# A change to a kernel

A Trainium2 kernel in raw Bass. Each change is traced through the code before it is run; then its result is given, and at the end why.

## The inputs

The reference program's inputs, by name, type and shape:

~~~text
x: float32 [32, 128, 128]
ctx_1024: float32 [32, 128, 128]
mask_BxSxS2_bf0: bool [32, 128, 128]
L0_attn_wq: float32 [1024, 128]
L0_attn_bq: float32 [1024]
L0_attn_wk: float32 [1024, 128]
L0_attn_bk: float32 [1024]
L0_attn_wv: float32 [1024, 128]
L0_attn_bv: float32 [1024]
L0_attn_wo: float32 [128, 1024]
L0_attn_bo: float32 [128]
L0_xattn_Wq: float32 [128, 128]
L0_xattn_bq: float32 [128]
L0_xattn_Wk: float32 [128, 128]
L0_xattn_bk: float32 [128]
L0_xattn_Wv: float32 [128, 128]
L0_xattn_bv: float32 [128]
L0_xattn_Wo: float32 [128, 128]
L0_xattn_bo: float32 [128]
L0_ffn_gamma: float32 [128]
L0_ffn_beta: float32 [128]
L0_ffn_Wr: float32 [128, 8]
L0_ffn_br: float32 [8]
L0_ffn_W1: float32 [8, 128, 512]
L0_ffn_b1: float32 [8, 512]
L0_ffn_W2: float32 [8, 512, 128]
L0_ffn_b2: float32 [8, 128]
L1_xattn_wq: float32 [128, 128]
L1_xattn_bq: float32 [128]
L1_xattn_wk: float32 [128, 128]
L1_xattn_bk: float32 [128]
L1_xattn_wv: float32 [128, 128]
L1_xattn_bv: float32 [128]
L1_xattn_wo: float32 [128, 128]
L1_xattn_bo: float32 [128]
L1_ffn_Wg: float32 [128, 16]
L1_ffn_bg: float32 [16]
L1_ffn_W1: float32 [16, 128, 512]
L1_ffn_b1: float32 [16, 512]
L1_ffn_W2: float32 [16, 512, 128]
L1_ffn_b2: float32 [16, 128]
~~~

## The kernel

This version passes the check below. Parts that the changes do not touch are left out, as marked.

~~~python
import concourse.bass as bass
from concourse import mybir
from contextlib import ExitStack
from dataclasses import dataclass
F32 = mybir.dt.float32
F16 = mybir.dt.float16
BF16 = mybir.dt.bfloat16
U32 = mybir.dt.uint32
I32 = mybir.dt.int32
U8 = mybir.dt.uint8
ALU = mybir.AluOpType
ACT = mybir.ActivationFunctionType
AX = mybir.AxisListType
P = 128
B = 32
S = 128
D = 128
H = 16
QUAD = 4
NQUAD = B // QUAD
UNITS = 4
HU = H // UNITS
LN_EPS = 1e-5
E0, E1 = 8, 16
F = 512
CAP1 = S * B // E1
WIDE = 256
TILES0 = 2 * S * B // WIDE + E0
RW = D + 2
SLOTS0 = E0 * S * B + (TILES0 - 2 * S * B // WIDE) * WIDE
SLOTS1 = E1 * CAP1
NSPLIT = 2
def hold(eng, s, value, held):
    eng.wait_ge(s, value)
    if not isinstance(value, int):
        eng.sem_inc(held, 1)
def release_semaphores(nc, sems):
    nc.clear_and_free_semaphores(sems)
    nc.all_engine_barrier()
@dataclass
class Mixture:
# ... lines 42 to 44 left out
    slots: object
    results: object
# ... lines 47 to 49 left out
    normed: bool
    early: int = 8
    ring: int = B
    rows: object = None
    w1h: object = None
    w1l: object = None
    w2h: object = None
    w2l: object = None
    b1p: object = None
    c2p: object = None
# ... lines 60 to 65 stand in the diff
def shared_mixture(nc, ctx, tag, w, k, slots, results, experts, top, tiles, normed):
    m = Mixture(tag=tag, w=w, k=k, slots=slots, results=results, E=experts, top=top, tiles=tiles, normed=normed)
    def sb(name, shape, dt=F32):
        return ctx.enter_context(nc.sbuf_tensor(f"{tag}_{name}", shape, dt))
    E = experts
    m.ring = 20 if normed else B
    m.rows = sb("rows", [P, top, m.ring, RW])
    m.w1h, m.w1l = sb("w1h", [P, m.early * F], F16), sb("w1l", [P, m.early * F], F16)
    m.w2h, m.w2l = sb("w2h", [P, m.early * F], F16), sb("w2l", [P, m.early * F], F16)
    m.b1p, m.c2p = sb("b1p", [P, E * F], F16), sb("c2p", [P, E * D], F16)
# ... lines 76 to 81 stand in the diff
    NU = B * UNITS
    ITEMS = ("ctxT", "k0", "k1", "k2", "k3", "xT", "q0", "q1", "q2", "q3", "v")
    NI = len(ITEMS)
    ITEM_SLOT = (-18, -17, -16, -14, -13, -11, -10, -8, -7, -5, -4)
    LOWS = NI - 1
    LA = 3
    NB = 4
    NXO = 4
    E, top, normed, planned, rows, RING = mix.E, mix.top, mix.normed, mix.planned, mix.rows, mix.ring
    mw, NSLOT = mix.w, mix.slots.shape[0]
    GROUPS = ((0, 8), (8, 8), (16, 4), (20, 4), (24, 4), (28, 4))
    NGRP, GMAX = len(GROUPS), 8
    TURN, LOGIT, RANK = (26, 29, 36) if normed else (23, 26, 33)
    APART = 4 // top
    REGION = S * B if planned else CAP1
# ... lines 97 to 100 left out
    NT, STEPS = mix.tiles, S * B // WIDE
    NF = F // P
    sems = []
    with ExitStack() as ctx:
        def sb(name, shape, dt=F32):
            return ctx.enter_context(nc.sbuf_tensor(f"{tag}_{name}", shape, dt))
        def many(name, count, shape, dt=F32):
            return [sb(f"{name}{i}", shape, dt) for i in range(count)]
        def sem(name):
            sems.append(nc.alloc_semaphore(f"{tag}_{name}"))
            return sems[-1]
        ident, identb = sb("ident", [P, P]), sb("identb", [P, P], BF16)
# ... lines 113 to 117 left out
        bias, low_rows, low_bias = sb("bias", [P, 2, UNITS]), sb("low_rows", [P, 2]), sb("low_bias", [P, 2, UNITS])
        vbias, vbias_b = sb("vbias", [P, 1]), sb("vbias_b", [P, P])
        obias, obias_v = sb("obias", [P, D]), sb("obias_v", [P, D])
        expo = sb("expo", [P, 2 * QUAD])
# ... lines 122 to 126 left out
        xh, xl, ch, cl = (sb(a, [P, QUAD * S], F16) for a in ("xh", "xl", "ch", "cl"))
        high = many("high", 2, [P, QUAD * S], F16)
        q = many("q", 2, [P, UNITS, QUAD * S], F16)
        krows = sb("krows", [P, UNITS, QUAD, S], F16)
        kblock = many("kblock", 2, [P, UNITS, QUAD, HU, S], F16)
# ... lines 132 to 134 left out
        turned = many("turned", 2, [P, UNITS * P])
# ... lines 136 to 138 left out
        NR = 2 if normed else 1
        mv = many("mv", 2, [P, QUAD, 2])
        rstd, nmr = many("rstd", 2, [P, NR, QUAD]), many("nmr", 2, [P, NR, QUAD])
        veps, nmean = sb("veps", [P, NR, QUAD]), sb("nmean", [P, 1, QUAD])
# ... lines 143 to 146 left out
        ids = sb("ids", [P, top, B], U32)
        rowsT = sb("rowsT", [P, QUAD * S])
# ... lines 149 to 159 left out
        send = sb("send", [P, B, top], U32)
# ... lines 161 to 163 left out
        if normed:
# ... lines 165 to 171 left out
        if planned:
            ebase, ebase_b = sb("ebase", [P, 1, E]), sb("ebase_b", [P, GMAX, E], BF16)
            steps, tile_no = sb("steps", [P, 1, STEPS]), sb("tile_no", [P, NT])
# ... lines 175 to 179 left out
        def ps(name):
            return ctx.enter_context(nc.psum_tensor(f"{tag}_{name}", [P, 512], F32))
# ... lines 182 to 185 left out
        s_ident, s_const, s_late = sem("const_ident"), sem("const_bias"), sem("const_late")
# ... lines 187 to 194 left out
        s_S, s_max, s_ST, s_exp = sem("scores_ps"), sem("max_done"), sem("scoresT_ps"), sem("exp_done")
# ... lines 196 to 198 left out
        s_oz, s_obh, s_obl, s_y, s_st, s_mv = (sem("obias_zero"), sem("obias_high"), sem("obias_low"), sem("y_sum"),
                                               sem("stats"), sem("variance"))
        s_half, s_rstd, s_ln = sem("rstd_half"), sem("rstd"), sem("ln_done")
        s_out = [sem(f"x_out{i}") for i in range(NXO)]
        s_rconst, s_rlate, s_k = sem("route_const"), sem("route_const_late"), sem("dve_step")
# ... lines 204 to 210 left out
        s_c, s_crow, s_c2h, s_c2l, s_c2p = (sem("const_ps"), sem("const_row"), sem("const_high"), sem("const_low"),
# ... lines 212 to 251 left out
        def wait(eng, s, value):
            if value > 0:
                eng.wait_ge(s, value)
# ... lines 255 to 268 left out
        def _(sp):
            def load(buf, sems_, frm, n):
                i = n % len(buf)
                sp.dma_start(buf[i][:], frm[QUAD * n:QUAD * n + QUAD].rearrange("b t d -> t b d")).then_inc(sems_[i], 16)
# ... lines 273 to 278 left out
            sp.dma_start(ident[:], k["ident"]).then_inc(s_ident, 16)
            load_weights("k")
            sp.dma_start(bias[:], w["bias"]).then_inc(s_const, 16)
            sp.dma_start(low_rows[:], k["low_rows"]).then_inc(s_const, 16)
# ... lines 283 to 286 left out
            for to, frm in ((identb[:], k["ident4"][:, 0:P]), (vbias[:], w["vbias"]), (expo[:], k["expo8"]),
                            (obias[:], w["obias"].partition_broadcast(P))):
                sp.dma_start(to, frm).then_inc(s_late, 16)
# ... lines 290 to 299 left out
            for t in range(FIRST, END):
# ... lines 301 to 318 left out
                if n is not None and n + 3 < NQUAD:
                    sp.wait_ge(s_y, 4 * n + 4)
                    load(xin, s_xin, src, n + 3)
                if t == -3:
                    for to, frm in rfirst:
                        sp.dma_start(to, frm).then_inc(s_rconst, 16)
                    for to, frm in rlate:
                        sp.dma_start(to, frm).then_inc(s_rlate, 16)
# ... lines 327 to 340 left out
            if normed:
                for i in range(NXO):
                    sp.wait_ge(s_out[i], 16 * (B // NXO))
# ... lines 344 to 350 left out
        def _(pe):
# ... lines 352 to 359 left out
            def emptied(i):
                if i < 0:
                    return
                _, what, n = work[i]
# ... lines 364 to 373 left out
            def item(i, what, n):
# ... lines 375 to 424 left out
                else:
                    a, c = what[0], slice(int(what[1]) * P, (int(what[1]) + 1) * P)
                    hi, lo = (ch, cl) if a == "k" else (xh, xl)
                    mm = three(out[:], wh[a][:, c], wl[a][:, c], hi[:], lo[:])
                mm.then_inc(s_item, 1)
            def scores(u):
# ... lines 431 to 443 left out
                nc.tensor.matmul(out[:], q[n % 2][:, g, b * S:(b + 1) * S],
                                 kblock[n % 2][:, g, b, :, :].rearrange("p j t -> p (j t)"),
                                 start=not masked, stop=True, skip_group_check=True).then_inc(s_S, 1)
# ... lines 447 to 471 left out
            def turn_back(row):
# ... lines 473 to 475 left out
                wait(pe, s_y, row)
# ... lines 477 to 479 left out
            def turn_att(row):
                pe.wait_ge(s_att, row + 1)
                nc.tensor.transpose(msc[:, 0:P], att[row % 2][:].rearrange("p h d -> p (h d)"), ident[:]).then_inc(s_aT, 1)
# ... lines 483 to 489 left out
            def constant_products():
# ... lines 491 to 501 left out
                mm.then_inc(s_c, 1)
# ... lines 503 to 527 left out
        def _(act):
# ... lines 529 to 531 left out
            def item(i, what, n):
# ... lines 533 to 547 left out
                else:
# ... lines 549 to 552 left out
                    nc.scalar.activation(high[m % 2][:], bank(i)[:], ACT.Identity, bias=low_bias[:, a, g:g + 1],
                                         scale=low_rows[:, a:a + 1]).then_inc(s_high, 1)
            def exp(u):
                act.wait_ge(s_ST, u + 1)
                wait(act, s_AV, u - 2)
                nc.scalar.activation(pt[u % 3][:], stp[u % 2][:], ACT.Exp, scale=scale).then_inc(s_exp, 1)
            def attended(row):
                act.wait_ge(s_AV, UNITS * (row + 1))
                wait(act, s_T4, row - 1)
                nc.scalar.copy(turned[row % 2][:], avp[:]).then_inc(s_ev, 1)
# ... lines 563 to 566 left out
            def norm(row):
                n, b = row // 4, row % 4
                act.wait_ge(s_rstd, n + 1)
                if normed:
                    wait(act, s_out[row % NXO], 16 * (row // NXO))
                    to = xout[row % NXO][:, 0, :]
                else:
                    to = rows[:, 0, row, 0:D]
                nc.scalar.activation(to, ysum[n % 2][:, b, :], ACT.Identity, scale=rstd[n % 2][:, 0, b:b + 1],
                                     bias=nmr[n % 2][:, 0, b:b + 1]).then_inc(s_ln, 1)
            def renorm(row):
# ... lines 578 to 580 left out
                nc.scalar.activation(xkeep[n % 2][:, b, :], ysum[n % 2][:, b, :], ACT.Identity,
                                     scale=rstd[n % 2][:, 1, b:b + 1], bias=nmr[n % 2][:, 1, b:b + 1]).then_inc(s_renorm, 1)
            def mask(n):
                act.wait_ge(s_min[n % 2], 16 * (n // 2 + 1))
                wait(act, s_S, 16 * (n - 1))
# ... lines 586 to 651 left out
        def _(pool):
# ... lines 653 to 673 left out
            def roots(n):
                i = n % 2
                pool.wait_ge(s_mv, 4 * n + 4)
# ... lines 677 to 683 left out
                nc.gpsimd.tensor_scalar(nmean[:, 0, :], mean, -1.0, None, ALU.mult).then_inc(s_half, 1)
# ... lines 685 to 688 left out
                nc.gpsimd.tensor_tensor(nmr[i][:], nmean[:].to_broadcast([P, NR, QUAD]), rstd[i][:], ALU.mult).then_inc(s_rstd, 1)
# ... lines 690 to 726 left out
        def _(dve):
            steps_done = [0]
            def link(ins):
                steps_done[0] += 1
                ins.then_inc(s_k, 1)
                dve.wait_ge(s_k, steps_done[0])
# ... lines 733 to 735 left out
            def item(i, what, n):
# ... lines 737 to 746 left out
                if what in ("ctxT", "xT"):
                    hi, lo = (ch, cl) if what == "ctxT" else (xh, xl)
                    nc.vector.tensor_tensor(lo[:], bank(i)[:], hi[:], ALU.subtract).then_inc(s_low, 1)
# ... lines 750 to 760 left out
            def peak(u):
                dve.wait_ge(s_S, u + 1)
# ... lines 763 to 765 left out
            def divide(row):
# ... lines 767 to 772 left out
                nc.vector.tensor_tensor(att[i][:], got[:, :, 0:DH], recip[i][:].unsqueeze(2).to_broadcast([P, H, DH]),
                                        ALU.mult).then_inc(s_att, 1)
# ... lines 775 to 777 left out
            def add(row):
# ... lines 779 to 784 left out
                nc.vector.tensor_tensor(ysum[n % 2][:, b, :], msc[:, P:2 * P], xin[n % 3][:, b, :], ALU.add).then_inc(s_y, 1)
                dve.wait_ge(s_y, row + 1)
                nc.vector.bn_stats(stats[row % 2][:], ysum[n % 2][:, b, :]).then_inc(s_st, 1)
                dve.wait_ge(s_st, row + 1)
                wait(dve, s_rstd, n - 1)
                nc.vector.bn_aggr(mv[n % 2][:, b, :], stats[row % 2][:]).then_inc(s_mv, 1)
# ... lines 791 to 841 left out
            def gates(g):
# ... lines 843 to 848 left out
                else:
                    link(nc.vector.reciprocal(gate(0), total[:, 0:size]))
                    nc.vector.tensor_tensor(gate(1), prob[:, 0:size, E], gate(0), ALU.mult).then_inc(s_gate, 1)
            def place_of(g):
# ... lines 853 to 865 left out
                else:
                    nc.vector.tensor_tensor(r, got_ranks, hot[0][:, 0:size, :], ALU.mult).then_inc(s_rank, 1)
# ... lines 868 to 877 left out
            def b1_low():
                dve.wait_ge(s_b1h, 2 if normed else 1)
# ... lines 880 to 898 left out
            def constant_rows():
                dve.wait_ge(s_c, 1)
# ... lines 901 to 911 left out
            dve.wait_ge(s_const, 16 * 2)
# ... lines 913 to 970 left out
    release_semaphores(nc, sems)
def own_attention_pass(nc, tag, src, dst, w, k, unused_slots, sums):
    HC = H // 2
    NU = B * UNITS
    PIECES = 2 * HC
    NF, NV = NQUAD * PIECES, NQUAD * 2 * QUAD
    AHEAD = 14
    NAT = 6
    NR = 3
    NQS = 3
    NXO = 4
    NST = 3
    sems = []
    with ExitStack() as ctx:
        def sb(name, shape, dt=F32):
            return ctx.enter_context(nc.sbuf_tensor(f"{tag}_{name}", shape, dt))
        def many(name, count, shape, dt=F32):
            return [sb(f"{name}{i}", shape, dt) for i in range(count)]
        def sem(name):
            sems.append(nc.alloc_semaphore(f"{tag}_{name}"))
            return sems[-1]
        ident, identb = sb("ident", [P, P]), sb("identb", [P, P], BF16)
# ... lines 993 to 999 left out
        bias = sb("bias", [P, 2, HC])
        vbias, vbias_b = sb("vbias", [P, HC]), sb("vbias_b", [P, HC, P])
        obias, obias4 = sb("obias", [P, D]), sb("obias4", [P, QUAD, D])
        expo = sb("expo", [P, 2])
# ... lines 1004 to 1014 left out
        ysum, stats, mv = many("ysum", 2, [P, D]), many("stats", 2, [P, 6]), many("mv", 2, [P, 2])
        veps, rstd = many("veps", 2, [P, 1]), many("rstd", 2, [P, 1])
# ... lines 1017 to 1020 left out
        def ps(name):
            return ctx.enter_context(nc.psum_tensor(f"{tag}_{name}", [P, 512], F32))
# ... lines 1023 to 1026 left out
        s_c = [sem(f"const{i}") for i in range(3)]
# ... lines 1028 to 1036 left out
        s_S, s_max, s_exp, s_rec, s_norm = (sem("scores_ps"), sem("max_done"), sem("exp_done"),
                                            sem("reciprocal"), sem("p_normed"))
        s_T, s_PT, s_AV, s_att, s_O = (sem("p_turned_ps"), sem("p_turned"), sem("attended_ps"),
                                       sem("attended"), sem("out_ps"))
        s_y, s_st, s_mv, s_rstd, s_ln = sem("y_sum"), sem("stats"), sem("variance"), sem("rstd"), sem("ln_done")
# ... lines 1042 to 1063 left out
        def wait(eng, s, value):
            if value > 0:
                eng.wait_ge(s, value)
# ... lines 1067 to 1070 left out
        def _(sp):
# ... lines 1072 to 1077 left out
            for to, frm in consts:
                sp.dma_start(to, frm).then_inc(s_c[0], 16)
            sp.dma_start(stage[1][:], w["k"]).then_inc(s_stage[1], 16)
            consts = [(tables[1][0][:], k["cosk"]), (tables[1][1][:], k["sink"]), (vbias[:], w["vbias"])]
            for to, frm in consts:
                sp.dma_start(to, frm).then_inc(s_c[1], 16)
# ... lines 1084 to 1087 left out
            for to, frm in consts:
                sp.dma_start(to, frm).then_inc(s_c[2], 16)
            load_x(1)
            for t in range(FIRST, LAST):
# ... lines 1092 to 1098 left out
                if 0 <= t < len(fills):
                    if t == 0:
                        sp.wait_ge(s_blank, 2)
                    to, frm = fills[t]
                    sp.dma_start(to, frm[:]).then_inc(s_fill, 16)
# ... lines 1104 to 1117 left out
            for i in range(NXO):
                sp.wait_ge(s_out[i], 16 * (B // NXO))
            sp.wait_ge(s_fill, 16 * len(fills))
        @block.tensor
        def _(pe):
# ... lines 1123 to 1126 left out
            def turn_x(n, t):
                pe.wait_ge(s_xin[n % 2], 16 * (n // 2 + 1))
                if n == 0:
                    pe.wait_ge(s_c[0], 16 * 4)
                wait(pe, s_xlo, n)
                wait(pe, s_y, outs_before(t))
# ... lines 1133 to 1136 left out
            def scores(u):
                n, b, g = unit(u)
                if u == 0:
                    pe.wait_ge(s_c[2], 16 * 4)
# ... lines 1141 to 1152 left out
                mm.then_inc(s_S, 1)
            def turn_p(u):
# ... lines 1155 to 1158 left out
                mm.then_inc(s_T, 1)
# ... lines 1160 to 1169 left out
            def values(i, t):
# ... lines 1171 to 1173 left out
                wait(pe, s_y, outs_before(t))
# ... lines 1175 to 1189 left out
            def out(row, t):
# ... lines 1191 to 1193 left out
                wait(pe, s_y, row)
# ... lines 1195 to 1224 left out
        def _(act):
# ... lines 1226 to 1233 left out
            def turned(u):
                act.wait_ge(s_T, u + 1)
                wait(act, s_AV, u - 1)
                nc.scalar.copy(pt[u % 2][:], ptp[u % 2][:]).then_inc(s_PT, 1)
            def exps(u):
# ... lines 1239 to 1241 left out
                for j in range(HU):
                    ins = nc.scalar.activation(p[i][:, j, :], scp[i][:, j * P:(j + 1) * P], ACT.Exp, scale=1.0,
                                               bias=negmax[i][:, j:j + 1], accum_out=total[i][:, j:j + 1])
                ins.then_inc(s_exp, 1)
            def qk_high(f):
                n, c, a = f // PIECES, f % PIECES // 2, f % 2
                act.wait_ge(s_qk, f + 1)
                wait(act, s_S, 16 * (n - 2) + (8 if c < 4 else 16))
# ... lines 1250 to 1284 left out
        def _(pool):
            def norm(u):
                i = u % 2
                pool.wait_ge(s_rec, u + 1)
                wait(pool, s_T, u - 1)
                nc.gpsimd.tensor_tensor(pn[i][:], p[i][:], recip[i][:].unsqueeze(2).to_broadcast([P, HU, P]), ALU.mult)\
                    .then_inc(s_norm, 1)
# ... lines 1292 to 1297 left out
            def residual(n):
# ... lines 1299 to 1301 left out
                wait(pool, s_y, 4 * (n - 1))
                nc.gpsimd.tensor_tensor(xres[n % 2][:], xin[n % 2][:], obias4[:], ALU.add).then_inc(s_res, 1)
            def root(row):
                pool.wait_ge(s_mv, row + 1)
# ... lines 1306 to 1308 left out
                nc.gpsimd.tensor_scalar(veps[i][:], mv[i][:, 1:2], LN_EPS, None, ALU.add).then_inc(s_rstd, 1)
                pool.wait_ge(s_rstd, 2 * row + 1)
                nc.gpsimd.tensor_tensor(rstd[i][:], veps[i][:], expo[:, 0:1], ALU.pow).then_inc(s_rstd, 1)
            nc.gpsimd.memset(unused[:], 1.0).then_inc(s_blank, 1)
            nc.gpsimd.memset(zeros[:], 0.0).then_inc(s_blank, 1)
            pool.wait_ge(s_c[2], 16 * 4)
# ... lines 1315 to 1325 left out
        def _(dve):
# ... lines 1327 to 1337 left out
            def peak(u):
                i = u % 2
                dve.wait_ge(s_S, u + 1)
# ... lines 1341 to 1343 left out
            def rotate(f):
# ... lines 1345 to 1348 left out
                nc.vector.scalar_tensor_tensor(out=crossed[i][:], in0=prj[f % 2][:], scalar=bias[:, a, c:c + 1],
                                               in1=tables[a][1][:], op0=ALU.add, op1=ALU.mult).then_inc(s_sin, 1)
                nc.vector.scalar_tensor_tensor(out=straight[i][:], in0=prj[f % 2][:], scalar=bias[:, a, c:c + 1],
                                               in1=tables[a][0][:], op0=ALU.add, op1=ALU.mult).then_inc(s_rot, 1)
# ... lines 1353 to 1357 left out
            def add(row):
# ... lines 1359 to 1361 left out
                nc.vector.tensor_tensor(ysum[row % 2][:], msc[:, 0:D], xres[row // 4 % 2][:, row % 4, :], ALU.add).then_inc(s_y, 1)
                dve.wait_ge(s_y, row + 1)
                nc.vector.bn_stats(stats[row % 2][:], ysum[row % 2][:]).then_inc(s_st, 1)
                dve.wait_ge(s_st, row + 1)
                nc.vector.bn_aggr(mv[row % 2][:], stats[row % 2][:]).then_inc(s_mv, 1)
            def norm(row):
                dve.wait_ge(s_rstd, 2 * row + 2)
                wait(dve, s_out[row % NXO], 16 * (row // NXO))
                nc.vector.tensor_scalar(xout[row % NXO][:, 0, :], ysum[row % 2][:], mv[row % 2][:, 0:1], rstd[row % 2][:], ALU.subtract, ALU.mult)\
                    .then_inc(s_ln, 1)
            split(0)
            low(0)
            dve.wait_ge(s_c[0], 16 * 4)
            dve.wait_ge(s_c[1], 16 * 3)
# ... lines 1376 to 1379 left out
            for t in range(FIRST + 1, LAST + 4):
# ... lines 1381 to 1393 left out
                if t == -AHEAD + 1:
                    dve.wait_ge(s_c[2], 16 * 4)
# ... lines 1396 to 1398 left out
                if done is not None:
                    norm(done)
                if row is not None:
                    add(row)
    release_semaphores(nc, sems)
def expert_pass(nc, mix, src, dst):
    tag, w, k, slots, results = mix.tag, mix.w, mix.k, mix.slots, mix.results
    E, NF, NT, W, top, normed, planned = mix.E, F // P, mix.tiles, WIDE, mix.top, mix.normed, mix.planned
    NW = W // P
    NSLOT = slots.shape[0]
    NRES = top * S * B
    FIRST_LATE, NS = 2 * mix.early, 2 * E
    NX = 8
    NY = 4
    NST = 6
    NGOT = 3
    sems = []
    with ExitStack() as ctx:
        def sb(name, shape, dt=F32):
            return ctx.enter_context(nc.sbuf_tensor(f"{tag}x_{name}", shape, dt))
        def sem(name):
            sems.append(nc.alloc_semaphore(f"{tag}x_{name}"))
            return sems[-1]
        def many(name, count, shape, dt=F32):
            return [sb(f"{name}{i}", shape, dt) for i in range(count)]
        def ps(name):
            return ctx.enter_context(nc.psum_tensor(f"{tag}x_{name}", [P, 512], F32))
        def wait(eng, s, value):
            if value > 0:
                eng.wait_ge(s, value)
        ident, expo4 = sb("ident", [P, P]), sb("expo4", [P, QUAD])
# ... lines 1430 to 1438 left out
        yo = many("yo", NY, [P, NW, D])
        if not normed:
            got, out = many("got", NGOT, [P, top, QUAD, D]), many("out", 2, [P, QUAD, D])
            stats, mv = many("stats", 2, [P, QUAD, 6]), many("mv", 2, [P, QUAD, 2])
            veps, rstd, nmean, nmr = (many(a, 2, [P, QUAD]) for a in ("veps", "rstd", "nmean", "nmr"))
# ... lines 1444 to 1447 left out
        s_const, s_expo, s_fill = sem("const"), sem("expo"), sem("filled")
# ... lines 1449 to 1451 left out
        s_H, s_hh, s_hl, s_Y, s_y = sem("hidden_ps"), sem("hidden_high"), sem("hidden_low"), sem("out_ps"), sem("out_sb")
        s_o = [sem(f"results_out{i}") for i in range(NY)]
        s_pos = sem("by_position")
        s_got = [sem(f"fetched{i}") for i in range(NGOT)]
        s_add, s_mv2, s_r2, s_out, s_st = (sem("sum_step"), sem("sum_variance"), sem("sum_rstd"), sem("sum_normed"),
                                           [sem(f"stored{i}") for i in range(2)])
        block = ctx.enter_context(nc.Block())
        def late_piece(n):
            e, second = divmod(n, 2)
            c, to = slice(e * F, (e + 1) * F), slice((e - mix.early) * F, (e - mix.early + 1) * F)
            return (w["w2"][:, c], w2h[:, to], w2l[:, to]) if second else (w["w1"][:, c], w1h[:, to], w1l[:, to])
# ... lines 1463 to 1467 left out
        def _(sp):
# ... lines 1469 to 1475 left out
            def load(j):
                if j >= NX:
                    sp.wait_ge(s_o[(j - NX) % NY], 16 * NW * ((j - NX) // NY + 1))
                sp.dma_start(xg[j % NX][:], rows_of(j).rearrange("(a p) d -> p a d", p=P)).then_inc(s_in[j % NX], 16)
            def load_weights(n):
                i = n - FIRST_LATE
                wait(sp, s_wl, i - NST + 1)
                sp.dma_start(stage[i % NST][:], late_piece(n)[0]).then_inc(s_stage[i % NST], 16)
            sp.dma_start(ident[:], k["ident"]).then_inc(s_const, 16)
# ... lines 1485 to 1490 stand in the diff
                for n in range(FIRST_LATE + NST + 2 * (j - NX), min(FIRST_LATE + NST + 2 * (j - NX) + 2, NS)):
                    load_weights(n)
                load(j)
            if normed:
                for a in range(4):
                    sp.dma_start(mix.by_position[32 * a:32 * a + 32].rearrange("b n t d -> b n (t d)"),
                                 src.rearrange("b (n a t) d -> a b n (t d)", a=4, t=4)[a]).then_inc(s_pos, 16)
                sp.wait_ge(s_pos, 64)
# ... lines 1499 to 1504 stand in the diff
                for t in range(top):
                    r = t * S * B + 4 * n * S
                    sp.dma_start(got[n % NGOT][:, t, :, :], results[r:r + 4 * S, :].rearrange("(b s) d -> s b d", s=S))\
                      .then_inc(s_got[n % NGOT], 16)
            def store(n):
                sp.wait_ge(s_out, n + 1)
                sp.dma_start(dst[4 * n:4 * n + 4].rearrange("b t d -> t b d"), out[n % 2][:]).then_inc(s_st[n % 2], 16)
            for n in range(NGOT):
# ... lines 1513 to 1517 left out
            for i in range(2):
                sp.wait_ge(s_st[i], 16 * NQUAD // 2)
        @block.tensor
        def _(pe):
            def turn(j):
                pe.wait_ge(s_in[j % NX], 16 * (j // NX) + 16)
                wait(pe, s_xl, j)
                for a in range(NW):
                    mm = nc.tensor.transpose(pT[:, a * P:(a + 1) * P], xg[j % NX][:, a, 0:D], ident[:])
                mm.then_inc(s_turn, 1)
            def up(j, e):
# ... lines 1529 to 1533 left out
                w1h, w1l, _, _, at_e = weights_of(e)
# ... lines 1535 to 1543 left out
            def down(j, e):
                i = j % 2
                pe.wait_ge(s_hl, j + 1)
                wait(pe, s_y, j - 1)
                if not planned:
                    wait(pe, s_wl, 2 * j + 2 - FIRST_LATE)
                _, _, w2h, w2l, at_e = weights_of(e)
# ... lines 1551 to 1559 left out
                mm.then_inc(s_Y, 1)
# ... lines 1561 to 1567 left out
            pe.wait_ge(s_const, 16)
# ... lines 1569 to 1572 left out
            for j in range(NT):
                if j + 2 < NT:
                    turn(j + 2)
                if j + 1 < NT:
                    up(j + 1, e[j + 1])
                down(j, e[j])
                if j + 2 < NT:
                    e.append(expert_of(j + 2))
        @block.scalar
        def _(act):
# ... lines 1583 to 1590 left out
            def hidden(j):
                i = j % 2
                act.wait_ge(s_H, j + 1)
                wait(act, s_Y, j - 1)
                for t in range(NH):
                    ins = nc.scalar.activation(hh[i][:, t * 512:(t + 1) * 512], pH[i][t][:], ACT.Relu)
                ins.then_inc(s_hh, 1)
            tile(0)
            tile(1)
            hidden(0)
            for j in range(NT):
                if j + 2 < NT:
                    tile(j + 2)
                if j + 1 < NT:
# ... lines 1605 to 1610 stand in the diff
                if n >= 2:
                    act.wait_ge(s_st[i], 16 * (n // 2))
                for b in range(QUAD):
                    ins = nc.scalar.activation(out[i][:, b, :], got[n % NGOT][:, 0, b, :], ACT.Identity, scale=rstd[i][:, b:b + 1],
                                               bias=nmr[i][:, b:b + 1])
                ins.then_inc(s_out, 1)
            for n in range(0 if normed else NQUAD):
                finish(n)
        @block.gpsimd
        def _(pool):
            nc.gpsimd.memset(ones_w[:], 1.0).then_inc(s_fill, 1)
            def root(n):
# ... lines 1623 to 1626 left out
                nc.gpsimd.tensor_scalar(veps[i][:], mv[i][:, :, 1], LN_EPS, None, ALU.add).then_inc(s_r2, 1)
                nc.gpsimd.tensor_scalar(nmean[i][:], mv[i][:, :, 0], -1.0, None, ALU.mult).then_inc(s_r2, 1)
                pool.wait_ge(s_r2, 4 * n + 2)
                nc.gpsimd.tensor_tensor(rstd[i][:], veps[i][:], expo4[:], ALU.pow).then_inc(s_r2, 1)
                pool.wait_ge(s_r2, 4 * n + 3)
                nc.gpsimd.tensor_tensor(nmr[i][:], nmean[i][:], rstd[i][:], ALU.mult).then_inc(s_r2, 1)
            for j in range(NT):
                pool.wait_ge(s_y, j + 1)
                for a in range(NW):
                    pool.indirect_dma_start(results, bass.IndirectOffsetOnAxis(ap=xg[j % NX][:, a, D:D + 1].bitcast(U32), axis=0),
                                            yo[j % NY][:, a, :], None, bounds_check=NRES - 1,
                                            oob_is_err=False).then_inc(s_o[j % NY], 16)
            pool.wait_ge(s_expo, 16)
            for n in range(0 if normed else NQUAD):
                root(n)
        @block.vector
        def _(dve):
# ... lines 1644 to 1658 left out
            def result(j):
                dve.wait_ge(s_Y, j + 1)
                wait(dve, s_o[j % NY], 32 * (j // NY))
                for a in range(NW):
                    ins = nc.vector.tensor_scalar(yo[j % NY][:, a, :], pY[j % 2][:, a * D:(a + 1) * D],
                                                  xg[j % NX][:, a, D + 1:D + 2], None, ALU.mult)
                ins.then_inc(s_y, 1)
# ... lines 1666 to 1668 left out
            for j in range(NT):
                if j + 2 < NT:
                    tile(j + 2)
                if j + 1 < NT:
# ... lines 1673 to 1681 left out
            def combine(n):
# ... lines 1683 to 1686 left out
                then(nc.vector.scalar_tensor_tensor(out=y[:, 0, :, :], in0=before, scalar=1.0,
                                                    in1=y[:, 0, :, :], op0=ALU.mult, op1=ALU.add))
                for b in range(QUAD):
                    ins = nc.vector.bn_stats(stats[i][:, b, :], y[:, 0, b, :])
                then(ins)
                if n >= 2:
                    dve.wait_ge(s_r2, 4 * (n - 2) + 4)
                for b in range(QUAD):
                    ins = nc.vector.bn_aggr(mv[i][:, b, :], stats[i][:, b, :])
                ins.then_inc(s_mv2, 1)
# ... lines 1697 to 1703 stand in the diff
    sems = []
    with ExitStack() as ctx:
        def sb(name, shape, dt):
            return ctx.enter_context(nc.sbuf_tensor(f"{tag}_{name}", shape, dt))
        def sem(name):
            sems.append(nc.alloc_semaphore(f"{tag}_{name}"))
# ... lines 1710 to 1742 stand in the diff
        def skewed(stages):
            for n in range(NG + max(lag for lag, _ in stages)):
                for lag, f in stages:
                    if max(-lag, 0) <= n - lag < NG:
# ... lines 1747 to 1758 stand in the diff
            sp.wait_ge(s_st, 64 * NG)
        @block.tensor
        def _(pe):
            pe.wait_ge(s_c, 64)
            tile = lambda t: slice(t * P, (t + 1) * P)
            def turn(n, i):
                pe.wait_ge(s_x, n + 1)
                late(pe, s_Ts, n, 2)
                for t in range(TG):
                    mm = nc.tensor.transpose(xTp[i][:, tile(t)], x[:, n, t, :], ident[:])
                mm.then_inc(s_T, 1)
            def score(n, i):
                pe.wait_ge(s_Ts, n + 1)
                late(pe, s_e, n, 2)
                nc.tensor.matmul(sc[i][:], identb[:], blocks[:], start=True, stop=False, skip_group_check=True)
                for t in range(TG):
                    mm = nc.tensor.matmul(sc[i][:, tile(t)], xT[i][:, tile(t)], xT[i][:, tile(t)], start=False,
                                          stop=True, skip_group_check=True)
                mm.then_inc(s_S, 1)
            def turn_p(n, i):
                pe.wait_ge(s_e, n + 1)
                late(pe, s_Ps, n, 2)
                for t in range(TG):
                    mm = nc.tensor.transpose(pTp[i][:, tile(t)], p[i][:, tile(t)], ident[:])
                mm.then_inc(s_P, 1)
            def attend(n, i):
                pe.wait_ge(s_Ps, n + 1)
                late(pe, s_y, n, 2)
                for t in range(TG):
                    mm = nc.tensor.matmul(yp[i][:, tile(t)], pT[i][:, tile(t)], x[:, n, t, :], start=True, stop=True)
                mm.then_inc(s_Y, 1)
# ... lines 1790 to 1796 stand in the diff
                    ins = nc.scalar.activation(x[:, n, t, :], first[i][:, t, :], ACT.Identity, scale=rstd0[i][:, t:t + 1],
                                               bias=nmr0[i][:, t:t + 1])
                ins.then_inc(s_x, 1)
            def turned(n, i):
                act.wait_ge(s_T, n + 1)
                late(act, s_S, n, 2)
                nc.scalar.copy(xT[i][:], xTp[i][:]).then_inc(s_Ts, 1)
            def exp(n, i):
                act.wait_ge(s_b, n + 1)
                late(act, s_P, n, 2)
                late(act, s_y, n, 2)
                for t in range(TG):
                    c = slice(t * P, (t + 1) * P)
                    ins = nc.scalar.activation(p[i][:, c], sc[i][:, c], ACT.Exp, scale=scale, bias=bias[i][:, t:t + 1],
                                               accum_out=total[i][:, t:t + 1])
                ins.then_inc(s_e, 1)
            def p_turned(n, i):
# ... lines 1814 to 1820 stand in the diff
                for t in range(2):
                    pool.wait_ge(s_part[t][chunk_of(n)], 64)
                late(pool, s_mv0, n, 2)
                nc.gpsimd.tensor_tensor(pair[i][:], part[0][:, n], part[1][:, n], ALU.add).then_inc(s_pair, 1)
            def first_roots(n, i):
                pool.wait_ge(s_mv0, n + 1)
                late(pool, s_x, n, 2)
                nc.gpsimd.tensor_scalar(veps0[i][:], mv0[i][:, :, 1], LN_EPS, None, ALU.add)
                nc.gpsimd.tensor_scalar(nmean0[i][:], mv0[i][:, :, 0], -1.0, None, ALU.mult).then_inc(s_half0, 1)
                pool.wait_ge(s_half0, 2 * n + 1)
                nc.gpsimd.tensor_tensor(rstd0[i][:], veps0[i][:], expo[:], ALU.pow).then_inc(s_half0, 1)
                pool.wait_ge(s_half0, 2 * n + 2)
# ... lines 1833 to 1842 stand in the diff
        @block.vector
        def _(dve):
            steps = [0]
            def link(ins):
                steps[0] += 1
                ins.then_inc(s_k, 1)
                dve.wait_ge(s_k, steps[0])
            def add_first(n, i):
                dve.wait_ge(s_pair, n + 1)
                late(dve, s_x, n, 2)
                link(nc.vector.scalar_tensor_tensor(out=first[i][:], in0=x[:, n], scalar=2.0, in1=pair[i][:],
                                                    op0=ALU.mult, op1=ALU.add))
                for t in range(TG):
                    ins = nc.vector.bn_stats(stats0[i][:, t, :], first[i][:, t, :])
                link(ins)
                late(dve, s_r0, n, 2)
                for t in range(TG):
                    ins = nc.vector.bn_aggr(mv0[i][:, t, :], stats0[i][:, t, :])
                ins.then_inc(s_mv0, 1)
            def peak(n, i):
                dve.wait_ge(s_S, n + 1)
                late(dve, s_e, n, 2)
                link(nc.vector.tensor_reduce(top[i][:], sc[i][:].rearrange("p (t c) -> p t c", t=TG), AX.X, ALU.max))
# ... lines 1866 to 1872 stand in the diff
                                                         scalar=recip[i][:, t:t + 1], in1=x[:, n, t, :],
                                                         op0=ALU.mult, op1=ALU.add)
                ins.then_inc(s_y, 1)
                dve.wait_ge(s_y, n + 1)
                for t in range(TG):
                    ins = nc.vector.bn_stats(stats[i][:, t, :], y[i][:, t, :])
                link(ins)
                for t in range(TG):
# ... lines 1881 to 1888 stand in the diff
            skewed([(5, norm), (4, add), (2, peak), (0, add_first)])
    release_semaphores(nc, sems)
def decoder_kernel(nc, out, **a):
    k = {n[2:]: v for n, v in a.items() if n.startswith("c_")}
    def group(tag):
        return {n[len(tag):]: v for n, v in a.items() if n.startswith(tag)}
    def rows(name, shape=(B, S, D)):
        return nc.dram_tensor(name, shape, F32, kind="Internal").ap()
    x1, x2, x4 = (rows(f"after{i}") for i in (1, 2, 4))
    slots0, results0 = rows("slots0", (SLOTS0, RW)), rows("results0", (2 * S * B, D))
    slots1, results1 = rows("slots1", (SLOTS1, RW)), rows("results1", (S * B, D))
    cross = float(8) ** -0.5
    own_attention_pass(nc, "own", a["x"], x1, group("own_"), k, (slots0, slots1), results1)
    with ExitStack() as shared:
# ... lines 1903 to 1910 stand in the diff
        expert_pass(nc, mix, None, out)
def constants():
    import numpy as np
    bf = mybir.dt.np(BF16)
    c = {"ident": np.eye(P, dtype=np.float32), "ident4": np.tile(np.eye(P, dtype=bf), (1, QUAD))}
    c["causal4"] = np.tile(np.triu(np.full((P, P), -1e30, np.float32), 1), (1, QUAD)).astype(bf)
    dh = 64
    theta = np.float32(10000.0) ** (np.arange(0, dh, 2, dtype=np.float32) / np.float32(dh))
    freqs = np.arange(S, dtype=np.float32)[:, None] * (np.float32(1.0) / theta)[None, :]
# ... lines 1920 to 1922 left out
    for name, scale in (("q", np.float32(dh ** -0.5)), ("k", np.float32(1))):
        c[f"cos{name}"] = np.ascontiguousarray(np.tile(np.cos(emb).T.astype(np.float32) * scale, (2, QUAD)))
        c[f"sin{name}"] = np.ascontiguousarray(np.tile((np.sin(emb) * sign).T.astype(np.float32)[partner] * scale, (2, QUAD)))
    own = np.zeros((P, 2, HU, P), np.float32)
    cross = np.zeros((P, UNITS, HU, P), np.float32)
    for u in range(UNITS):
        for part in range(NSPLIT):
            for j in range(HU):
                own[32 * u + HU * part + j, u % 2, j, :] = 1
                cross[32 * u + HU * part + j, u, j, :] = 1
# ... lines 1933 to 1938 left out
    c["expo"] = np.full((P, 2), -0.5, np.float32)
    c["expo8"] = np.full((P, 2 * QUAD), -0.5, np.float32)
    c["expo4"] = np.full((P, QUAD), -0.5, np.float32)
# ... lines 1942 to 1945 left out
    c["region"] = np.tile(np.arange(16, dtype=np.float32) * (S * B), (P, 1))
    for n in (4, 8):
        c[f"keep{n}"] = np.tile((np.arange(16 * n) % n != 0).astype(np.float32), (P, 1))
    c["ids"] = (np.arange(2 * B, dtype=np.uint32)[None, :] * S + np.arange(P, dtype=np.uint32)[:, None]).astype(np.uint32)
    c["tile_at"] = np.tile(np.arange(TILES0, dtype=np.float32) * WIDE, (P, 1))
    c["steps"] = np.tile(np.arange(S * B // WIDE, dtype=np.float32) * WIDE, (P, 1))
    c["tile_no"] = np.tile(np.arange(TILES0, dtype=np.float32), (P, 1))
    at = np.arange(P) // B
    c["blocks"] = np.tile(np.where(at[:, None] == at[None, :], np.float32(0), np.float32(-1e30)).astype(bf), (1, 4))
    return c
def rows_own(t):
    import numpy as np
    out = np.zeros((P, 8) + t.shape[1:], t.dtype)
# ... lines 1959 to 1962 left out
def rows_cross(t):
    import numpy as np
    out = np.zeros((P, 4) + t.shape[1:], t.dtype)
# ... lines 1966 to 1970 left out
def attention_layout(own, wq, bq, wk, bk, wv, bv, wo, bo):
# ... lines 1972 to 1974 left out
    no = wo.shape[1] // P
# ... lines 1976 to 1978 left out
    r["bias"] = np.ascontiguousarray(np.stack([rows(bq), rows(bk)], axis=1))
    return r
def mixture_layout(w1, b1, w2, b2):
    import numpy as np
    e = w1.shape[0]
# ... lines 1984 to 1987 left out
def lay_out(inputs):
# ... lines 1989 to 1991 left out
    get = lambda tag, names: [f[f"{tag}_{n}"] for n in names]
# ... lines 1993 to 2001 left out
    arrays = {"x": f["x"], "ctx": f["ctx_1024"], "mask": f["mask_BxSxS2_bf0"]}
# ... lines 2003 to 2018 left out
~~~

## The check

Each version is built for the chip and then run in the instruction-level simulator with its race detector on. The run must end, and the outputs must be finite and agree with the reference within bounds. A version can fail by a data race, a semaphore race, a deadlock, NaN or inf, wrong values, a read of memory that it has not written, or a refusal by the build. The simulator fills memory that was never written with NaN and refuses most reads of bytes that still belong to an earlier tile.

## Change 1, to the kernel above

~~~diff
--- before.py
+++ after.py
@@ -60,6 +60,7 @@
     tile_expert: object = None
     tile_row: object = None
     by_position: object = None
+    closing: object = None
     @property
     def planned(self):
         return self.top == 2
@@ -76,6 +77,32 @@
     if m.planned:
         m.tile_expert, m.tile_row = sb("tile_expert", [P, tiles], I32), sb("tile_row", [P, tiles], I32)
     return m
+@dataclass
+class Closing:
+    ident: object
+    identb: object
+    blocks: object
+    expo: object
+    part: list
+    s_const: object
+    s_part: list
+    CHUNKS = ((0, 1), (1, 2), (2, 4), (4, 6), (6, 8))
+    def load_constants(self, eng, k):
+        for to, frm in ((self.expo, k["expo4"]), (self.ident, k["ident"]), (self.identb, k["ident4"][:, 0:P]),
+                        (self.blocks, k["blocks"])):
+            eng.dma_start(to[:], frm).then_inc(self.s_const, 16)
+    def load_parts(self, eng, t, results):
+        by_row = results.rearrange("(t b n a q) d -> t a b n (q d)", t=2, b=B, a=4, q=4)
+        for c, (lo, hi) in enumerate(self.CHUNKS):
+            for a in range(4):
+                eng.dma_start(self.part[t][32 * a:32 * a + 32, lo:hi].rearrange("b n q d -> b n (q d)"), by_row[t, a, :, lo:hi])\
+                   .then_inc(self.s_part[t][c], 16)
+def closing_inputs(nc, ctx, tag):
+    def sb(name, shape, dt=F32):
+        return ctx.enter_context(nc.sbuf_tensor(f"{tag}_{name}", shape, dt))
+    return Closing(sb("ident", [P, P]), sb("identb", [P, P], BF16), sb("blocks", [P, 4 * P], BF16), sb("expo", [P, 4]),
+                   [sb(f"part{t}", [P, S // 16, 4, D]) for t in range(2)], nc.alloc_semaphore(f"{tag}_const"),
+                   [[nc.alloc_semaphore(f"{tag}_part{t}{c}") for c in range(len(Closing.CHUNKS))] for t in range(2)])
 def cross_attention_pass(nc, tag, src, ctx_src, mask_src, dst, w, k, scale, mix):
     masked = mask_src is not None
     DH, W = 8, 32
@@ -1485,6 +1512,8 @@
             for j in range(NX):
                 load(j)
             sp.dma_start(expo4[:], k["expo4"]).then_inc(s_expo, 16)
+            if normed:
+                mix.closing.load_constants(sp, k)
             for n in range(FIRST_LATE, min(FIRST_LATE + NST, NS)):
                 load_weights(n)
             for j in range(NX, NT):
@@ -1499,6 +1528,7 @@
             for i in range(NY):
                 sp.wait_ge(s_o[i], 32 * (NT // NY))
             if normed:
+                mix.closing.load_parts(sp, 0, results)
                 return
             def fetch(n):
                 wait(sp, s_out, n - 2)
@@ -1605,6 +1635,10 @@
                     hidden(j + 1)
                 for n in range(FIRST_LATE + 2 * j, min(FIRST_LATE + 2 * j + 2, NS)):
                     high(n)
+            if normed:
+                for i in range(NY):
+                    act.wait_ge(s_o[i], 32 * (NT // NY))
+                mix.closing.load_parts(act, 1, results)
             def finish(n):
                 i = n % 2
                 act.wait_ge(s_r2, 4 * n + 4)
@@ -1697,7 +1731,7 @@
             for n in range(0 if normed else NQUAD):
                 combine(n)
     release_semaphores(nc, sems)
-def position_attention_pass(nc, tag, x, results, dst, k):
+def position_attention_pass(nc, tag, x, closing, dst):
     scale = float(D) ** -0.5
     TG = 4
     NG = S // (4 * TG)
@@ -1710,33 +1744,25 @@
             return sems[-1]
         def two(name, shape, dt=F32):
             return [sb(f"{name}{i}", shape, dt) for i in range(2)]
-        ident, identb, blocks = sb("ident", [P, P], F32), sb("identb", [P, P], BF16), sb("blocks", [P, TG * P], BF16)
-        expo = sb("expo", [P, TG], F32)
+        ident, identb, blocks, expo, part = closing.ident, closing.identb, closing.blocks, closing.expo, closing.part
         out = sb("out", [P, NG, TG, D], F32)
-        part = [sb(f"part{t}", [P, NG, TG, D], F32) for t in range(2)]
         pair, first, stats0, mv0 = two("pair", [P, TG, D]), two("first", [P, TG, D]), two("stats0", [P, TG, 6]), two("mv0", [P, TG, 2])
         veps0, rstd0, nmean0, nmr0 = (two(n, [P, TG]) for n in ("veps0", "rstd0", "nmean0", "nmr0"))
         xT, p, pT = two("xT", [P, TG * P]), two("p", [P, TG * P]), two("pt", [P, TG * P])
         top, bias, total, recip = (two(n, [P, TG]) for n in ("top", "bias", "total", "recip"))
         y, stats, mv = two("y", [P, TG, D]), two("stats", [P, TG, 6]), two("mv", [P, TG, 2])
-        veps, rstd = two("veps", [P, TG]), two("rstd", [P, TG])
+        veps, rstd, nmean, nmr = (two(n, [P, TG]) for n in ("veps", "rstd", "nmean", "nmr"))
         xTp, sc, pTp, yp = [[ctx.enter_context(nc.psum_tensor(f"{tag}_{n}{i}", [P, 512], F32)) for i in range(2)]
                             for n in ("xTp", "sc", "pTp", "yp")]
-        s_c, s_T, s_Ts, s_S, s_b, s_e, s_P, s_Ps, s_Y, s_y, s_mv, s_r, s_o, s_st, s_k = (
-            sem(n) for n in ("const", "turned", "turned_sb", "scores", "bias", "exp", "p_turned", "p_turned_sb",
+        s_T, s_Ts, s_S, s_b, s_e, s_P, s_Ps, s_Y, s_y, s_mv, s_r, s_o, s_st, s_k = (
+            sem(n) for n in ("turned", "turned_sb", "scores", "bias", "exp", "p_turned", "p_turned_sb",
                              "out_ps", "summed", "variance", "rstd", "normed", "stored", "step"))
         s_pair, s_mv0, s_half0, s_r0, s_x = sem("pair"), sem("variance0"), sem("rstd0_half"), sem("rstd0"), sem("x_normed")
-        CHUNKS = ((0, 1), (1, 2), (2, 4), (4, 6), (6, 8))
-        s_part = [[sem(f"part{t}{c}") for c in range(len(CHUNKS))] for t in range(2)]
+        s_c, s_part = closing.s_const, closing.s_part
+        sems += [s_c] + s_part[0] + s_part[1]
         block = ctx.enter_context(nc.Block())
         def chunk_of(n):
-            return next(c for c, (lo, hi) in enumerate(CHUNKS) if lo <= n < hi)
-        def load_parts(eng, t):
-            by_row = results.rearrange("(t b n a q) d -> t a b n (q d)", t=2, b=B, a=4, q=TG)
-            for c, (lo, hi) in enumerate(CHUNKS):
-                for a in range(4):
-                    eng.dma_start(part[t][32 * a:32 * a + 32, lo:hi].rearrange("b n q d -> b n (q d)"), by_row[t, a, :, lo:hi])\
-                       .then_inc(s_part[t][c], 16)
+            return next(c for c, (lo, hi) in enumerate(closing.CHUNKS) if lo <= n < hi)
         def late(eng, s, n, back):
             if n >= back:
                 eng.wait_ge(s, n - back + 1)
@@ -1747,12 +1773,8 @@
                         f(n - lag, (n - lag) % 2)
         @block.sync
         def _(sp):
-            for to, frm in ((expo[:], k["expo4"]), (ident[:], k["ident"]), (identb[:], k["ident4"][:, 0:P]),
-                            (blocks[:], k["blocks"])):
-                sp.dma_start(to, frm).then_inc(s_c, 16)
-            load_parts(sp, 0)
             for n in range(NG):
-                sp.wait_ge(s_o, n + 1)
+                sp.wait_ge(s_o, 2 * n + 2)
                 for a in range(4):
                     sp.dma_start(dst[:, 4 * (4 * n + a):4 * (4 * n + a) + TG, :], out[32 * a:32 * a + 32, n])\
                       .then_inc(s_st, 16)
@@ -1790,7 +1812,6 @@
             skewed([(3, attend), (2, turn_p), (1, score), (0, turn)])
         @block.scalar
         def _(act):
-            load_parts(act, 1)
             def normed(n, i):
                 act.wait_ge(s_r0, n + 1)
                 for t in range(TG):
@@ -1814,7 +1835,13 @@
                 act.wait_ge(s_P, n + 1)
                 late(act, s_Y, n, 2)
                 nc.scalar.copy(pT[i][:], pTp[i][:]).then_inc(s_Ps, 1)
-            skewed([(3, p_turned), (2, exp), (1, turned), (0, normed)])
+            def norm(n, i):
+                act.wait_ge(s_r, 3 * n + 3)
+                for t in range(TG // 2, TG):
+                    ins = nc.scalar.activation(out[:, n, t, :], y[i][:, t, :], ACT.Identity, scale=rstd[i][:, t:t + 1],
+                                               bias=nmr[i][:, t:t + 1])
+                ins.then_inc(s_o, 1)
+            skewed([(5, norm), (3, p_turned), (2, exp), (1, turned), (0, normed)])
         @block.gpsimd
         def _(pool):
             def add_parts(n, i):
@@ -1833,10 +1860,14 @@
                 nc.gpsimd.tensor_tensor(nmr0[i][:], nmean0[i][:], rstd0[i][:], ALU.mult).then_inc(s_r0, 1)
             def roots(n, i):
                 pool.wait_ge(s_mv, n + 1)
-                late(pool, s_o, n, 2)
-                nc.gpsimd.tensor_scalar(veps[i][:], mv[i][:, :, 1], LN_EPS, None, ALU.add).then_inc(s_r, 1)
-                pool.wait_ge(s_r, 2 * n + 1)
+                if n >= 2:
+                    pool.wait_ge(s_o, 2 * n - 2)
+                nc.gpsimd.tensor_scalar(veps[i][:], mv[i][:, :, 1], LN_EPS, None, ALU.add)
+                nc.gpsimd.tensor_scalar(nmean[i][:], mv[i][:, :, 0], -1.0, None, ALU.mult).then_inc(s_r, 1)
+                pool.wait_ge(s_r, 3 * n + 1)
                 nc.gpsimd.tensor_tensor(rstd[i][:], veps[i][:], expo[:], ALU.pow).then_inc(s_r, 1)
+                pool.wait_ge(s_r, 3 * n + 2)
+                nc.gpsimd.tensor_tensor(nmr[i][:], nmean[i][:], rstd[i][:], ALU.mult).then_inc(s_r, 1)
             add_parts(0, 0)
             pool.wait_ge(s_c, 64)
             skewed([(4, roots), (0, first_roots), (-1, add_parts)])
@@ -1866,7 +1897,8 @@
                 nc.vector.tensor_scalar(bias[i][:], top[i][:], -scale, None, ALU.mult).then_inc(s_b, 1)
             def add(n, i):
                 dve.wait_ge(s_Y, n + 1)
-                late(dve, s_o, n, 2)
+                if n >= 2:
+                    dve.wait_ge(s_o, 2 * n - 2)
                 link(nc.vector.reciprocal(recip[i][:], total[i][:]))
                 for t in range(TG):
                     ins = nc.vector.scalar_tensor_tensor(out=y[i][:, t, :], in0=yp[i][:, t * D:(t + 1) * D],
@@ -1881,8 +1913,8 @@
                     ins = nc.vector.bn_aggr(mv[i][:, t, :], stats[i][:, t, :])
                 ins.then_inc(s_mv, 1)
             def norm(n, i):
-                dve.wait_ge(s_r, 2 * n + 2)
-                for t in range(TG):
+                dve.wait_ge(s_r, 3 * n + 2)
+                for t in range(TG // 2):
                     ins = nc.vector.tensor_scalar(out[:, n, t, :], y[i][:, t, :], mv[i][:, t, 0:1],
                                                   rstd[i][:, t:t + 1], ALU.subtract, ALU.mult)
                 ins.then_inc(s_o, 1)
@@ -1903,8 +1935,9 @@
         mix = shared_mixture(nc, shared, "mix0", group("mix0_"), k, slots0, results0, E0, 2, TILES0, True)
         cross_attention_pass(nc, "cross0", x1, a["ctx"], a["mask"], x2, group("cross0_"), k, cross, mix)
         mix.by_position = shared.enter_context(nc.sbuf_tensor("mix0_by_position", [P, S // 16, 4, D], F32))
+        mix.closing = closing_inputs(nc, shared, "closing")
         expert_pass(nc, mix, x2, None)
-        position_attention_pass(nc, "position", mix.by_position, results0, x4, k)
+        position_attention_pass(nc, "position", mix.by_position, mix.closing, x4)
     with ExitStack() as shared:
         mix = shared_mixture(nc, shared, "mix1", group("mix1_"), k, slots1, results1, E1, 1, E1, False)
         cross_attention_pass(nc, "cross1", x4, a["ctx"], None, None, group("cross1_"), k, cross, mix)
~~~

### Trace

1. The diff, in its order.
   - `Mixture.closing`: a new field.
   - `Closing`, `closing_inputs`: own ident, identb, blocks, expo, `part[0..1]`, `s_const` and ten `s_part`.
   - Expert pass, SP: `load_constants` early, `load_parts(sp, 0, results)` at the end.
   - Expert pass, ACT: waits on `s_o[i]`, then `load_parts(act, 1, results)`.
   - Position pass: takes `closing`, drops its own loads, adds `nmean`, `nmr`, appends the closing semaphores to `sems`.
   - SP store wait: `s_o` n+1 becomes 2n+2.
   - ACT: new `norm` at lag 5 for t = 2, 3, incrementing `s_o`.
   - Pool `roots`: three `s_r` steps per n, `s_o` wait 2n-2.
   - DVE: `add` waits `s_o` 2n-2; `norm` covers t = 0, 1 and waits 3n+2.
   - Decoder: `closing_inputs` before the expert pass.

2. Constants. Four DMAs each give 16 to `s_const`; `pe.wait_ge(s_c, 64)` and `pool.wait_ge(s_c, 64)` need all four. PE uses ident, identb, blocks; Pool uses expo. The names are the same objects, since the position pass unpacks `closing`. Closed by those two waits.

3. Does part 1 read `results` before the scatters land? NT is 2*4096/256+8 = 40. Each `s_o[i]` receives two DMAs of 16 for ten tiles, so 320, and `32 * (NT // NY)` is 320. Only the full count passes. The scatters are issued from Pool, and ACT now waits for their completion before issuing its own DMAs. SP does the same before part 0. Closed by the two wait loops.

4. May the parts still be in flight when the expert pass ends? Their targets are in the `shared` stack, and their semaphores are not in the expert pass's `sems`, so its release neither frees nor clears them. In the position pass `pool.wait_ge(s_part[t][chunk_of(n)], 64)` takes four DMAs of 16 per chunk. The chunks (0,1),(1,2),(2,4),(4,6),(6,8) cover n = 0..7, so Pool waits for all ten before release. Shapes: `part` is [P, 8, 4, D], the old [P, NG, TG, D]. Closed.

5. Space. Closing adds 2*16384 + 512 + 256 + 1024 + 16 = 34576 bytes per partition to the expert pass. The shared part there is rows 20800, weights 32768, b1p and c2p 10240, by_position 16384, so about 80 KB, making about 115 KB. Several expert buffers are left out, so the full total cannot be formed; the visible ones (xg 8320, yo 4096) are small against the roughly 208 KiB usable. The position pass only moves these bytes and adds 64. Nothing printed points to an overflow.

6. Pool `roots`. Per n, the increments are: nmean gives 3n+1, pow gives 3n+2, nmr gives 3n+3. The veps write has no increment; the nmean instruction after it carries one. Both work on the same partitions per core, and each Q7 core takes its own share of one instruction after its share of the previous, so the wait 3n+1 covers veps for pow. DVE norm needs rstd, so 3n+2; ACT norm needs nmr, so 3n+3. Only Pool increments `s_r`. Closed for the counts.

7. ACT norm operands. `y[i]` is written by DVE add(n); add increments s_y, then stats, then s_mv; Pool waits s_mv n+1 before s_r, so ACT has y ordered through Pool. The scale and bias are [P, 1] columns in SBUF, legal for an ACTIVATE. -mean*rstd is the right bias. `out` t = 2, 3 is disjoint from DVE's t = 0, 1. NG = 8; ACT norm runs at steps 5..12, and both engines' last norm is n = 7, for a total of 16 increments; SP's last wait is 16. No deadlock by count.

8. Who meets `sp.wait_ge(s_o, 2 * n + 2)`? `s_o` now has two independent producers, DVE norm and ACT norm. For n = 0 the value 2 is intended to be DVE norm(0) plus ACT norm(0). Can DVE norm(1) supply the second increment instead? DVE's order is norm(0) at step 5, add(1), peak(3), add_first(5), then norm(1) at step 6.
   - add(1): n < 2, no `s_o` wait; it needs attend(1), thus ACT p_turned(1), at ACT step 4.
   - peak(3): needs score(3), thus ACT turned(3), at step 4; and s_e >= 2, exp(1), at step 3.
   - add_first(5): `late(dve, s_x, 5, 2)` is s_x >= 4, normed(3), at step 3. Its s_pair wait needs add_parts(5), which Pool issues after first_roots(4); that one needs s_x >= 3 and mv0(4), both earlier.
   - norm(1): s_r >= 5, from roots(1), with no `s_o` wait as n < 2.
   
   ACT norm(0) is the first item of ACT step 5. Everything DVE norm(1) needs ends at ACT step 4. So no edge orders ACT norm(0) before DVE norm(1).

9. Is there a hidden edge from Pool? ACT norm(0) waits s_r 3, which Pool gives before roots(1). That enables ACT norm(0) but does not complete it. Thus {DVE norm(0), DVE norm(1)} can reach 2 with ACT norm(0) unfinished, and SP would store `out[.., 0]` with t = 2, 3 not written. The suspicion holds.

10. A middle trip, n = 4. `pool.wait_ge(s_o, 6)` in roots(4) is meant to cover norm(2) on both engines. DVE norm(0..3) is four increments, ACT norm(0), norm(1) two: sum 6. DVE norm(3) needs roots(3), whose wait is `s_o` >= 4, met without ACT norm(2). Before it, DVE add(3) also waits only 4. So 6 can come without ACT norm(2), and Pool would rewrite rstd[0] and nmr[0], which ACT norm(2) reads. DVE add(4) has the same wait of 6, with DVE norm(0..3) already behind it on its own queue, so its only proof is that ACT has done two norms, not three; `y[0]` can be rewritten under ACT norm(2).

11. Does the last trip escape? SP's 16 needs all sixteen, so n = 7 is sound; the earlier waits are not. The waits at 2, 4, and so on are all meetable by different sets of increments.

12. Weighing. The moved loads, the closing semaphores, the `s_r` counts and the operand forms hold up. The fault is the shared counter `s_o`: its intermediate waits do not name which engine incremented. This ambiguity exists in the dependency structure on every schedule, while the stale store or overwrite needs ACT to lag DVE by a norm. A race detector would be expected to report the semaphore first, at `s_o` >= 2, with a data race on `out`, `rstd` or `y` as its consequence. The forecast is a semaphore race.

Verdict before the run: it fails with a semaphore race (chance of passing: 7 in 100).

### Result

The version failed with a semaphore race.

~~~text
SemaphoreRace: DVE (I-25804) increments semaphore 122:position_normed from 2 to 3 and is not ordered after SP (I-25111)'s wait for it >= 2, which can be met by Activation (I-25406) (incremented it to 2) and also by this update: on hardware the wait may pass after either.
~~~

## Trying a fix

Steps 8 and 9 found it: SP (I-25111) waits for `s_o` >= 2 at n = 0; Activation (I-25406) is ACT `norm(0)`, and DVE (I-25804), raising 2 to 3, is `norm(1)`. Each engine needs its own counter, also at step 10's two waits.

~~~diff
--- before.py
+++ after.py
@@ -1759,4 +1759,5 @@
                              "out_ps", "summed", "variance", "rstd", "normed", "stored", "step"))
         s_pair, s_mv0, s_half0, s_r0, s_x = sem("pair"), sem("variance0"), sem("rstd0_half"), sem("rstd0"), sem("x_normed")
+        s_oa = sem("normed_act")
         s_c, s_part = closing.s_const, closing.s_part
         sems += [s_c] + s_part[0] + s_part[1]
@@ -1775,5 +1776,6 @@
         def _(sp):
             for n in range(NG):
-                sp.wait_ge(s_o, 2 * n + 2)
+                sp.wait_ge(s_o, n + 1)
+                sp.wait_ge(s_oa, n + 1)
                 for a in range(4):
                     sp.dma_start(dst[:, 4 * (4 * n + a):4 * (4 * n + a) + TG, :], out[32 * a:32 * a + 32, n])\
@@ -1841,5 +1843,5 @@
                     ins = nc.scalar.activation(out[:, n, t, :], y[i][:, t, :], ACT.Identity, scale=rstd[i][:, t:t + 1],
                                                bias=nmr[i][:, t:t + 1])
-                ins.then_inc(s_o, 1)
+                ins.then_inc(s_oa, 1)
             skewed([(5, norm), (3, p_turned), (2, exp), (1, turned), (0, normed)])
         @block.gpsimd
@@ -1861,6 +1863,6 @@
             def roots(n, i):
                 pool.wait_ge(s_mv, n + 1)
-                if n >= 2:
-                    pool.wait_ge(s_o, 2 * n - 2)
+                late(pool, s_o, n, 2)
+                late(pool, s_oa, n, 2)
                 nc.gpsimd.tensor_scalar(veps[i][:], mv[i][:, :, 1], LN_EPS, None, ALU.add)
                 nc.gpsimd.tensor_scalar(nmean[i][:], mv[i][:, :, 0], -1.0, None, ALU.mult).then_inc(s_r, 1)
@@ -1898,6 +1900,6 @@
             def add(n, i):
                 dve.wait_ge(s_Y, n + 1)
-                if n >= 2:
-                    dve.wait_ge(s_o, 2 * n - 2)
+                late(dve, s_o, n, 2)
+                late(dve, s_oa, n, 2)
                 link(nc.vector.reciprocal(recip[i][:], total[i][:]))
                 for t in range(TG):
~~~

`s_o` now counts only DVE norms and `s_oa` only ACT norms, so n+1 of each proves both halves for SP, and n-1 of each frees `y`, `rstd` and `nmr`. ACT `norm(n-2)` precedes the waits of trip n without a cycle. One more semaphore is needed. The remaining risk is a second fault in the moved loads or left-out lines; the counts printed there hold, so passing is likely. Chance of passing: 88 in 100.

The patched version passed the check.

The run confirms that with `s_oa` beside `s_o` the semaphore race is gone and no second fault shows in the moved loads; the patched version was not run on a chip. The patch cures the fault: each count now has one producer, working in order. DVE and ACT still share the norm, so no part of the change is given up. The hunks in Pool `roots` and DVE `add` were not tested alone.

## Why change 1 failed

An increment that a wait did not count, and that can stand in for one it counted, is safe only when it is ordered after the wait, or after the increments that the wait counted. DVE `norm(1)` is ordered after neither. Before the change DVE alone incremented `s_o`, in order, so n+1 could only mean norms 0 to n.

The code shows that a chip could be harmed: DVE `norm(0)` and `norm(1)` alone reach 2, and SP would then store `out[32 * a:32 * a + 32, n]` with t = 2, 3 not yet written by ACT.

The trace in hindsight. The forecast of a semaphore race was right, and steps 8 and 9 decided it.

Step 10 is right that "6 can come without ACT norm(2)": DVE norm(0..3) and ACT norm(0), norm(1) make it. Its conclusion is false, that roots(4) or add(4) could then overwrite what ACT norm(2) reads, and so is its claim that the wait of 6 is the "only proof" add(4) has. add(4) first waits for `s_Y` at 5, which needs attend(4) and so p_turned(4). ACT issues p_turned(4) at its step 7, after norm(2), on a queue that the Trainium skill's page on PSUM calls strict FIFO. roots(4) waits for `s_mv` at 5, which comes after add(4). So `y[0]`, `rstd[0]` and `nmr[0]` are safe, and the patched version keeps that chain too.

Step 12 repeats the error with "`rstd` or `y` as its consequence"; only `out` is exposed. Step 5 took the size of `xg` from left-out lines. The patched version passed, which settles its space doubt.

To carry over. When a second engine starts incrementing a semaphore whose waits count one producer's trips, check for each intermediate count whether the faster engine's next increment can stand in for the slower one's. Before claiming a buffer overwrite too, follow the other waits and the slower engine's queue order.
